# A change to a kernel

A Trainium2 kernel in raw Bass. Each change is traced through the code before it is run; then its result is given, and at the end why.

## The inputs

From the reference program:

~~~python
kernel_name = 'mk_xattn_ffn_d1_seqx_r8_068f8f'
~~~

The reference program's inputs, by name, type and shape:

~~~text
x: float32 [8, 128, 512]
ctx_4096: float32 [8, 128, 512]
L0_xattn_Wq: float32 [512, 4096]
L0_xattn_Wk: float32 [512, 512]
L0_xattn_Wv: float32 [512, 512]
L0_xattn_Wo: float32 [4096, 512]
L0_ffn_w_gate: float32 [1376, 512]
L0_ffn_w_up: float32 [1376, 512]
L0_ffn_w_down: float32 [512, 1376]
~~~

## The kernel

This version passes the check below. Parts that the changes do not touch are left out, as marked.

~~~python
from contextlib import ExitStack
import concourse.bass as bass
from concourse import mybir
F32 = mybir.dt.float32
F16 = mybir.dt.float16
I32 = mybir.dt.int32
ALU = mybir.AluOpType
ACT = mybir.ActivationFunctionType
AX = mybir.AxisListType
P = 128
B, T, H = 8, 128, 512
TOK = B * T
HC = H // P
NG, GH, D = 4, 8, 128
FF = 1376
FT = -(-FF // P)
BLK = 32
QUADS = 16
UNITS = 3 * FT
X_SCALE = 2.0 ** 6
W_SCALE = 2.0 ** 10
QKV_SCALE = 2.0 ** 6
P_SCALE = 2.0 ** 12
PROJ_OUT = QKV_SCALE / (X_SCALE * W_SCALE)
HEAD_OUT = QKV_SCALE / (P_SCALE * QKV_SCALE)
WO_OUT = 1.0 / (QKV_SCALE * W_SCALE)
SCORE = float(D) ** -0.5 / QKV_SCALE ** 2
QMAX = 65535.0
ROUND1 = 1.5 * 2.0 ** 23
SIG_STEPS = 65536.0
WMAX = 7.0
KB = 256
AHEAD = 2
Q_AHEAD = 6
STEPS = NG * QUADS
LATE = STEPS - Q_AHEAD
CAP = QMAX + 0.5 - 2.0 ** -6
SIG_TOP = 11.090339630053647
LOWEST = ((0, 4), (4, 8), (8, FT))
XQ_PIECES = [(0, 0, 256), (0, 256, 512)] + [(c, 0, 512) for c in range(1, HC)] + [(c, 512, 1024) for c in range(HC)]
OQ_PIECES = [(0, 0, 2), (0, 2, 5), (0, 5, FT)] + [(b, *span) for b in range(1, B) for span in ((0, 5), (5, FT))]
X2_AT = {60: (0, 1), 61: (2, 3), 62: (4, 5), 63: (6,)}
EXT_AT = {51: 0, 53: 1, 55: 2, 57: 3, 61: 4, 62: 5, 63: 6}
EARLY = 4
SLOT_OF = (8, 11, 15, 25)
WO_AT = (1, 2, 3, 4, 5, 6, 13, 14)
WQ_AT = (7, 8, 8, 9, 10, 10, 11, 11)
def units_at(t, stage):
    n = t - stage
    return (EARLY + n // 2,) if n >= 0 and n % 2 == 0 and EARLY + n // 2 < UNITS else ()
def units_in(slot, stage):
    return tuple(v for v, s in enumerate(SLOT_OF) if s + stage == slot)
def wo_at(t):
    g, k = t // QUADS, t % QUADS
    return tuple((g + 1) * GH + j for j in range(GH) if WO_AT[j] == k and g < NG - 1)
def wq_at(t):
    g, k = t // QUADS, t % QUADS
    return tuple((g + 1) * GH + j for j in range(GH) if WQ_AT[j] == k and g < NG - 1)
def build(nc, x, ctx_t, wq, wk, wv, wo, w_units, w_ready, out):
    stack = ExitStack()
    with stack:
        arena = stack.enter_context(nc.sbuf_tensor("arena", [P, 204 * KB], F32))
        def f32(kb, n):
            return arena[:, kb * KB:kb * KB + n]
        def f16(kb, n):
            return arena[:, kb * KB:kb * KB + n // 2].bitcast(F16)
        def small(name, shape, dt=F32):
            return stack.enter_context(nc.sbuf_tensor(name, shape, dt))
        def sem(name):
            return stack.enter_context(nc.semaphore(name))
# ... lines 71 to 74 left out
        wo_s = f16(112, 16384).rearrange("p (b r h n) -> p b r h n", b=2, r=2, h=GH)
# ... lines 76 to 79 left out
        o_s = f16(168, 1024).rearrange("p (r t) -> p r t", r=2)
# ... lines 81 to 105 left out
        nmax = small("nmax", [P, 4])
        psums = small("psums", [P, 2, 4])
        rsum = small("rsum", [P, 2, 4])
        mhalf = small("mhalf", [P, B])
        bn = small("bn", [P, B, 6])
        mv = small("mv", [P, B, 2])
        veps = small("veps", [P, B])
        rstd = small("rstd", [P, B])
        amax = small("amax", [P, 2, 16])
        wscale = small("wscale", [P, 2, 16])
        winv = small("winv", [P, 2, 16])
        stats = small("stats", [P, 5, 2, 2 * FT + 1])
        x_worst = small("x_worst", [P, 4])
        top = small("top", [P, 4])
        spare = small("spare", [P, 1])
        top_i = top[:, :].bitcast(I32)
        y_ext = small("y_ext", [P, B, 2])
        worst = small("worst", [P, 2])
        worst_all = small("worst_all", [P, 2])
        qc = small("qc", [P, 5, 12])
        QX, QG, QU, QP, QO = range(5)
        psum = stack.enter_context(nc.psum_tensor("bank", [P, 8, 512], F32))
        banks = [psum[:, i, :] for i in range(8)]
        SC, OB, YB, QB, WB = 0, 4, 5, 6, 7
        def UP_BANK(n):
            return (4 + n) % 8
        ctx_loaded = [sem(f"ctx_loaded{c}") for c in range(HC + 1)]
        wk_loaded = [sem(f"wk_loaded{c}") for c in range(HC)]
        wv_loaded, x_loaded = sem("wv_loaded"), [sem("x_loaded0"), sem("x_loaded1")]
        wq_loaded = [sem("wq_loaded0"), sem("wq_loaded1")]
        wo_loaded = [sem("wo_loaded0"), sem("wo_loaded1")]
        f_loaded, w_stored = sem("f_loaded"), [sem("w_stored0"), sem("w_stored1")]
        wg_loaded, wu_loaded, wd_loaded = sem("wg_loaded"), sem("wu_loaded"), sem("wd_loaded")
        stored = sem("stored")
        ident_set, mhalf_set, stats_set, warm_set = sem("ident_set"), sem("mhalf_set"), sem("stats_set"), sem("warm_set")
        src_hi, src_lo = sem("src_hi"), sem("src_lo")
        wk_hi, wk_lo, wv_hi, wv_lo = sem("wk_hi"), sem("wk_lo"), sem("wv_hi"), sem("wv_lo")
        kv_mm, kv_hi, kv_free = sem("kv_mm"), sem("kv_hi"), sem("kv_free")
        x_hi, x_lo, x_turned_in = sem("x_hi"), sem("x_lo"), [sem("x_turned_in0"), sem("x_turned_in1")]
        ln_stat, ln_mv = sem("ln_stat"), sem("ln_mv")
        ln_var, ln_rstd, ln_out = sem("ln_var"), sem("ln_rstd"), sem("ln_out")
        wq_hi, wq_lo, wo_hi, wo_lo = sem("wq_hi"), sem("wq_lo"), sem("wo_hi"), sem("wo_lo")
# ... lines 148 to 150 left out
        pv_mm, o_hi, o_lo = sem("pv_mm"), sem("o_hi"), sem("o_lo")
        wo_mm, y_add = sem("wo_mm"), sem("y_add")
# ... lines 153 to 155 left out
        ln2_stat, ln2_mv, ln2_var, ln2_rstd, ln2_out = (sem(n) for n in ("ln2_stat", "ln2_mv", "ln2_var", "ln2_rstd", "ln2_out"))
        x2_mm, x2_copied, y_ext_out, x2_stat = sem("x2_mm"), sem("x2_copied"), sem("y_ext_out"), sem("x2_stat")
# ... lines 158 to 178 left out
        def _(sp):
            for c in range(HC):
                sp.dma_start(wkv_raw[:, 0, c], wk_d[:, c]).then_inc(wk_loaded[c], 16)
                sp.dma_start(ctx_raw[:, c, 0:512], ctx_d[:, c, 0:512]).then_inc(ctx_loaded[c], 16)
            sp.dma_start(ctx_raw[:, :, 512:TOK], ctx_d[:, :, 512:TOK]).then_inc(ctx_loaded[HC], 16)
            for half in range(2):
                sp.dma_start(y[:, 4 * half:4 * half + 4, :], x_d[:, 4 * half:4 * half + 4, :]).then_inc(x_loaded[half], 16)
            sp.dma_start(wkv_raw[:, 1], wv_d).then_inc(wv_loaded, 16)
            def load_wq(n):
                if n >= 2:
                    sp.wait_ge(wq_lo, n - 1)
                sp.dma_start(wq_raw[:, n % 2], wq_d[:, :, n * D:(n + 1) * D]).then_inc(wq_loaded[n % 2], 16)
            def load_wo(n):
                if n >= 2:
                    sp.wait_ge(wo_lo, n - 1)
                sp.dma_start(wo_raw[:, n % 2], wo[n * D:(n + 1) * D, :]).then_inc(wo_loaded[n % 2], 16)
            def load_unit(v):
                if v >= 1:
                    sp.wait_ge(w_norm, v)
                sp.dma_start(f_raw, units_d[:, v, :]).then_inc(f_loaded, 16)
            def store_unit(v):
                sp.wait_ge(w_lo, v + 1)
                sp.dma_start(ready_d[:, v, :], f_out[:, v % 2].rearrange("p r n -> p (r n)")).then_inc(w_stored[v % 2], 16)
            def turn_x(b):
                sp.wait_ge(x_lo, b + 1)
                sp.dma_start_transpose(src_t[:, 5, :, :, b * P:(b + 1) * P].rearrange("p r c t -> p (r c) t"),
                                       x_16[:, b].rearrange("p r n -> p (r n)")).then_inc(x_turned_in[b // 4], 16)
            def turn_p(t):
                sp.wait_ge(p_lo, t + 1)
                sp.dma_start_transpose(pt_s[:, t % 2].rearrange("p r c (h t) -> p (r c h) t", h=4),
                                       p_16[:, t % 2].rearrange("p r n -> p (r n)")).then_inc(pt_loaded[t % 2], 16)
            def load_turned(dst, u, loaded):
                sp.dma_start_transpose(dst.rearrange("p r (c n) -> p (r c) n", n=P), w_ready[u]).then_inc(loaded, 16)
            for n in range(2):
                load_wq(n)
# ... lines 214 to 226 left out
            for t in range(STEPS):
# ... lines 228 to 236 left out
                if t % QUADS == 0 and t < STEPS - QUADS:
                    load_wo((t // QUADS + 1) * GH)
                    load_wo((t // QUADS + 1) * GH + 1)
                if t + 1 < STEPS:
                    turn_p(t + 1)
                for v in units_at(t, 1):
                    if v + 1 < UNITS:
                        load_unit(v + 1)
                if t == STEPS - QUADS + 1:
                    sp.wait_ge(pv_mm, STEPS - QUADS)
                    for j, s in enumerate(w_stored):
                        sp.wait_ge(s, 16 * ((2 * FT + 1 - j) // 2))
                if STEPS - QUADS + 1 <= t < STEPS - QUADS + 1 + FT:
                    u = t - (STEPS - QUADS + 1)
                    load_turned(wgu[:, u], u, wg_loaded)
                    load_turned(wgu[:, FT + u], FT + u, wu_loaded)
            for j, s in enumerate(w_stored):
                sp.wait_ge(s, 16 * ((UNITS + 1 - j) // 2))
            sp.wait_ge(wo_mm, STEPS)
            for u in range(FT):
                load_turned(wd_s[:, u], 2 * FT + u, wd_loaded)
            for b in range(B - 1):
                sp.wait_ge(y_ready, b + 1)
                sp.dma_start(out_d[:, b, :], y[:, b, :]).then_inc(stored, 16)
            for half in range(2):
                sp.wait_ge(y_ready, B + half)
                sp.dma_start(out_d[:, B - 1, half * 256:half * 256 + 256],
                             y[:, B - 1, half * 256:half * 256 + 256]).then_inc(stored, 16)
            sp.wait_ge(stored, 16 * (B + 1))
        @block.tensor
        def _(pe):
            def three(bank, a, b, chunks, start=True, stop=True):
                last = None
                for c in range(chunks):
                    for n, (i, j) in enumerate(((0, 0), (0, 1), (1, 0))):
                        last = nc.tensor.matmul(bank, a(i, c), b(j, c), start=start and c == 0 and n == 0,
                                                stop=stop and c == chunks - 1 and n == 2)
                return last
            def k_tile(slot, n, half, g):
                pe.wait_ge(kv_free, n)
                three(banks[g][:, :], lambda r, c: wkv_s[:, 0, r, c, g * D:(g + 1) * D],
                      lambda r, c: src_t[:, slot, r, c, half * 512:(half + 1) * 512], HC).then_inc(kv_mm, 1)
            def v_tile(slot, n, tile, j):
                pe.wait_ge(kv_free, n)
                three(banks[j][:, :], lambda r, c: src_t[:, slot, r, c, tile * P:(tile + 1) * P],
                      lambda r, c: wkv_s[:, 1, r, c, :], HC).then_inc(kv_mm, 1)
            def keep_warm(n):
                for _ in range(n):
                    nc.tensor.matmul(banks[OB][:, :], warm[:, 0:P], warm[:, :], start=True, stop=True)
            pe.wait_ge(warm_set, 1)
            keep_warm(10)
            pe.wait_ge(kv_free, NG)
            for c in range(HC):
                pe.wait_ge(wk_lo, c + 1)
                pe.wait_ge(src_lo, c + 1)
                for g in range(NG):
# ... lines 293 to 295 left out
                    if c == HC - 1:
                        mm.then_inc(kv_mm, 1)
            for g in range(NG):
                for pair in range(2):
                    pe.wait_ge(src_lo, HC + 1 + pair)
                    mm = three(banks[4 + g][:, :], lambda r, c: wkv_s[:, 0, r, 2 * pair + c, g * D:(g + 1) * D],
                               lambda r, c: src_t[:, 0, r, 2 * pair + c, 512:TOK], HC // 2, start=pair == 0, stop=pair == 1)
                mm.then_inc(kv_mm, 1)
            pe.wait_ge(wv_lo, 1)
            for b in range(B):
# ... lines 306 to 310 left out
            def q_head(f, i):
                h, pair = 2 * (f % 4) + i, f % QUADS // 4
                return three(banks[QB + f % 2][:, i * 256:i * 256 + 256],
                             lambda r, c: wq_s[:, r, c, h * D:(h + 1) * D],
                             lambda r, c: src_t[:, 5, r, c, pair * 256:(pair + 1) * 256], HC)
            def q_first(f):
                if f % QUADS < 4:
                    pe.wait_ge(wq_lo, f // QUADS * GH + 2 * (f % QUADS) + 2)
                if f >= 2:
                    pe.wait_ge(q_lo, f - 1)
                q_head(f, 0)
            def q_second(f):
                q_head(f, 1).then_inc(q_mm, 1)
            def scores(t):
# ... lines 325 to 328 left out
                for j in range(2):
                    if t >= 2:
                        pe.wait_ge(exp_out, 4 * t - 6 + 2 * j)
                    for hh in (2 * j, 2 * j + 1):
                        h = hq * 4 + hh
                        o = banks[SC + 2 * (t % 2) + j][:, (hh % 2) * 256:(hh % 2) * 256 + 256].rearrange("p (u t) -> p u t", u=2)
                        for n, (i, r) in enumerate(((0, 0), (0, 1), (1, 0))):
                            mm = nc.tensor.matmul(o, q_s[:, buf, i, h, (b % 2) * P:(b % 2) * P + P],
                                                  kv5[:, g + 1, r, :, b * P:(b + 1) * P], start=n == 0, stop=n == 2)
                mm.then_inc(sc_mm, 1)
            def head_out(t):
                g, b = t // QUADS, t % QUADS // 2
                if t == 0:
                    pe.wait_ge(kv_free, 35)
                pe.wait_ge(pt_loaded[t % 2], 16 * (t // 2 + 1))
                for c in range(2):
                    for n, (i, r) in enumerate(((0, 0), (0, 1), (1, 0))):
                        mm = nc.tensor.matmul(banks[OB][:, :], kv[:, g + 1, 2 + i, (c * B + b) * P:(c * B + b + 1) * P],
                                              pt_s[:, t % 2, r, c, :], start=c == 0 and n == 0, stop=c == 1 and n == 2)
                mm.then_inc(pv_mm, 1)
            def project(t):
                par, hq = t // QUADS % 2, t % 2
                if t == 0:
                    pe.wait_ge(kv_free, 36)
                if t % QUADS == 0:
                    pe.wait_ge(wo_lo, t // QUADS * GH + GH)
                if hq == 0 and t >= 2:
                    pe.wait_ge(y_add, t // 2)
                pe.wait_ge(o_hi, t + 1)
                for hh in range(4):
                    for r in range(2):
                        nc.tensor.matmul(banks[YB][:, :], o_s[:, 0, hh * P:(hh + 1) * P], wo_s[:, par, r, hq * 4 + hh, :],
                                         start=hq == 0 and hh == 0 and r == 0, stop=False)
                pe.wait_ge(o_lo, t + 1)
                for hh in range(4):
                    mm = nc.tensor.matmul(banks[YB][:, :], o_s[:, 1, hh * P:(hh + 1) * P], wo_s[:, par, 0, hq * 4 + hh, :],
                                          start=False, stop=hq == 1 and hh == 3)
                mm.then_inc(wo_mm, 1)
            def transpose_x2(b):
                if b == 0:
                    pe.wait_ge(ident_set, 2)
                pe.wait_ge(ln2_out, b + 1)
                if b >= 2:
                    pe.wait_ge(x2_copied, b - 1)
                for c in range(HC):
                    mm = nc.tensor.transpose(banks[QB + b % 2][:, c * P:(c + 1) * P], xln2[:, b, c * P:(c + 1) * P], ident[:, :])
                mm.then_inc(x2_mm, 1)
            def x_value_tile(i):
                if i >= 2:
                    pe.wait_ge(kv_free, 27 + i)
                three(banks[OB + i % 2][:, :], lambda r, c: src_t[:, 5, r, c, i * P:(i + 1) * P],
                      lambda r, c: wkv_s[:, 1, r, c, :], HC).then_inc(kv_mm, 1)
# ... lines 381 to 390 left out
                x_value_tile(i)
            for f in range(4, Q_AHEAD):
                q_first(f)
                q_second(f)
            for t in range(STEPS):
                f = t + Q_AHEAD
                if t + AHEAD < STEPS:
                    scores(t + AHEAD)
                if t >= 1:
                    project(t - 1)
                if f < STEPS:
                    q_first(f)
                head_out(t)
                if f < STEPS:
                    q_second(f)
                for b in X2_AT.get(t, ()):
                    transpose_x2(b)
            project(STEPS - 1)
            keep_warm(15)
            pe.wait_ge(worst_out, 1)
            nc.tensor.transpose(banks[SC][0:1, 0:P], worst[:, 0:1], ident[:, :])
            nc.tensor.transpose(banks[SC][0:1, P:2 * P], worst[:, 1:2], ident[:, :]).then_inc(x_turned, 1)
            pe.wait_ge(ones_set, 1)
            pe.wait_ge(x_top, 1)
            nc.tensor.matmul(banks[SC + 1][:, 0:2], ones[0:1, :], x_worst[0:1, 0:2], start=True, stop=True).then_inc(x_spread, 1)
            transpose_x2(B - 1)
            keep_warm(14)
            def ffn_part(m, th, t, c, bank):
                for n, (i, j) in enumerate(((0, 0), (0, 1), (1, 0))):
                    mm = nc.tensor.matmul(banks[bank][:, :], wgu[:, m * FT + t, i, c * P:(c + 1) * P],
                                          xq[:, j, c, th * 512:(th + 1) * 512],
                                          start=c == 0 and n == 0, stop=c == HC - 1 and n == 2)
                return mm
            def gate_tiles(th, first):
                for t in range(first, FT):
                    pe.wait_ge(g_free, th * FT + t + 1)
                    for c in range(HC):
                        mm = ffn_part(0, th, t, c, t % 4)
                    mm.then_inc(g_mm, 1)
            pe.wait_ge(wg_loaded, 16 * FT)
            for half in range(2):
                pe.wait_ge(xq_lo, half + 1)
                for t in range(3):
                    for n, (i, j) in enumerate(((0, 0), (0, 1), (1, 0))):
                        nc.tensor.matmul(banks[t][:, half * 256:half * 256 + 256], wgu[:, t, i, 0:P],
                                         xq[:, j, 0, half * 256:half * 256 + 256], start=half == 0 and n == 0, stop=False)
            for c in range(1, HC):
                pe.wait_ge(xq_lo, c + 2)
                for t in range(3):
                    mm = ffn_part(0, 0, t, c, t)
                    if c == HC - 1:
                        mm.then_inc(g_mm, 1)
            for c in range(HC):
                mm = ffn_part(0, 0, 3, c, 3)
            mm.then_inc(g_mm, 1)
            gate_tiles(0, 4)
            pe.wait_ge(g_free, FT + 1)
            for c in range(HC):
                pe.wait_ge(xq_lo, HC + c + 2)
                mm = ffn_part(0, 1, 0, c, 0)
            mm.then_inc(g_mm, 1)
            gate_tiles(1, 1)
            pe.wait_ge(wu_loaded, 16 * FT)
            for n in range(2 * FT):
# ... lines 455 to 458 left out
                if n < 2 * FT - 1:
                    for c in range(HC):
                        mm = ffn_part(1, n // FT, n % FT, c, UP_BANK(n))
                    mm.then_inc(u_mm, 1)
            for half in range(2):
                pe.wait_ge(u_free, 2 * FT + half - 8)
                for c in range(HC):
                    for n, (i, j) in enumerate(((0, 0), (0, 1), (1, 0))):
                        mm = nc.tensor.matmul(banks[UP_BANK(2 * FT - 1 + half)][:, 0:256],
                                              wgu[:, 2 * FT - 1, i, c * P:(c + 1) * P],
                                              xq[:, j, c, 512 + half * 256:768 + half * 256],
                                              start=c == 0 and n == 0, stop=c == HC - 1 and n == 2)
                mm.then_inc(u_mm, 1)
            pe.wait_ge(u_free, 2 * FT + 1)
            pe.wait_ge(worst_out, 5)
            keep_warm(10)
            pe.wait_ge(wd_loaded, 16 * FT)
            for b in range(B):
# ... lines 477 to 479 left out
                for k, (at, to) in enumerate(parts):
                    for t in range(FT):
# ... lines 482 to 484 left out
                        for m, (h, r) in enumerate(((0, 0), (0, 1), (1, 0))):
                            mm = nc.tensor.matmul(banks[b % 4 + 4 * k][:, at:to], oq[:, h, t, b * P:(b + 1) * P], wd_s[:, t, r, at:to],
                                                  start=t == 0 and m == 0, stop=t == FT - 1 and m == 2)
                    mm.then_inc(d_mm, 1)
        @block.scalar
        def _(act):
            def hi(dst, src, scale):
                return nc.scalar.activation(dst, src, ACT.Copy, scale=scale)
            def wq_upper(n):
                act.wait_ge(wq_loaded[n % 2], 16 * (n // 2 + 1))
                hi(wq_s[:, 0, :, n % GH * D:(n % GH + 1) * D], wq_raw[:, n % 2], W_SCALE).then_inc(wq_hi, 1)
            def wo_upper(n):
                act.wait_ge(wo_loaded[n % 2], 16 * (n // 2 + 1))
                hi(wo_s[:, n // GH % 2, 0, n % GH, :], wo_raw[:, n % 2], W_SCALE).then_inc(wo_hi, 1)
            def unit_hi(v):
                act.wait_ge(w_dq, v + 1)
                if v >= 2:
                    act.wait_ge(w_stored[v % 2], 16 * (v // 2))
                hi(f_out[:, v % 2, 0], f_w[:, v % 2], W_SCALE).then_inc(w_hi, 1)
            def k_hi(n, src, half, g, bank):
                act.wait_ge(kv_mm, n)
                at = half * 512 + src * TOK
                hi(kv[:, 1 + g, 0, at:at + 512], banks[bank][:, :], PROJ_OUT).then_inc(kv_hi, 1)
            def v_hi(n, col, bank):
                act.wait_ge(kv_mm, n)
                hi(kv[:, 1:5, 2, col:col + P], banks[bank][:, :].rearrange("p (g d) -> p g d", g=NG), PROJ_OUT).then_inc(kv_hi, 1)
            def x_upper(b):
                if b == 0:
                    act.wait_ge(wv_lo, 1)
                act.wait_ge(ln_out, b + 1)
                hi(x_16[:, b, 0, :], xln[:, b, :], 1.0).then_inc(x_hi, 1)
            def q_upper(f):
                act.wait_ge(q_mm, f + 1)
                head = 2 * (f % 4)
                hi(q_s[:, f // 4 % 2, 0, head:head + 2, :], banks[QB + f % 2][:, :].rearrange("p (h t) -> p h t", h=2),
                   PROJ_OUT).then_inc(q_hi, 1)
            def exps(t):
                if t >= 2:
                    act.wait_ge(p_lo, t - 1)
                act.wait_ge(max_out, t + 1)
                for hh in range(4):
                    bank = banks[SC + 2 * (t % 2) + hh // 2]
                    nc.scalar.activation(p_s[:, t % 2, :, hh, :],
                                         bank[:, (hh % 2) * 256:(hh % 2) * 256 + 256].rearrange("p (c t) -> p c t", c=2), ACT.Exp,
                                         bias=nmax[:, hh:hh + 1], scale=SCORE,
                                         accum_out=psums[:, t % 2, hh:hh + 1]).then_inc(exp_out, 1)
            def p_upper(t):
                act.wait_ge(norm_out, t + 1)
                hi(p_16[:, t % 2, 0, :], p_s[:, t % 2].rearrange("p c h t -> p (c h t)"), 1.0).then_inc(p_hi, 1)
            def copy_x2(b):
                act.wait_ge(x2_mm, b + 1)
                nc.scalar.activation(x2t[:, :, b * P:(b + 1) * P], banks[QB + b % 2][:, :].rearrange("p (c t) -> p c t", c=HC),
                                     ACT.Copy, scale=1.0).then_inc(x2_copied, 1)
# ... lines 538 to 601 left out
            def rounded(dst, src, q):
                return nc.scalar.activation(dst, src, ACT.Identity, scale=qc[:, q, 6:7], bias=qc[:, q, 7:8])
            act.wait_ge(x2_copied, 8)
            act.wait_ge(q_inv, 1)
            for c, first, end in XQ_PIECES:
                rounded(x2t_i[:, c, first:end], x2t[:, c, first:end], QX).then_inc(xq_round, 1)
            act.wait_ge(ident_set, 2)
            nc.scalar.activation(spare[:, :], ident[:, 0:1], ACT.Sigmoid)
            def gate_round(t):
                rounded(gate_i[:, t, :], gate[:, t, :], QG).then_inc(g_round, 1)
            act.wait_ge(q_inv, 2)
            rounded(top_i[:, 0:1], worst_all[:, 0:1], QG).then_inc(top_round, 1)
            gate_round(0)
            gate_round(1)
# ... lines 616 to 627 left out
            def p_rounded(t):
                rounded(gate_i[:, t, :], gate[:, t, :], QP).then_inc(p_round, 1)
# ... lines 630 to 637 left out
            def oq_half(i):
                b, first, end = OQ_PIECES[i]
                act.wait_ge(oq_round, i + 1)
                hi(oq[:, 0, first:end, b * P:(b + 1) * P], up_i[:, first:end, b * P:(b + 1) * P], 0.5).then_inc(oq_hi, 1)
# ... lines 642 to 650 left out
        def _(dve):
            def lo(dst, src, part, scale):
                return nc.vector.scalar_tensor_tensor(out=dst, in0=src, scalar=scale, in1=part, op0=ALU.mult, op1=ALU.subtract)
            chained = [0]
            def chain(instruction):
                chained[0] += 1
                instruction.then_inc(dve_chain, 1)
                dve.wait_ge(dve_chain, chained[0])
            dve.sem_inc(kv_free, 4)
            dve.sem_inc(g_free, 3)
            nc.vector.memset(mhalf[:, :], -0.5).then_inc(mhalf_set, 1)
            nc.vector.memset(stats[:, :, :, :], 0.0).then_inc(stats_set, 1)
            dve.wait_ge(stats_set, 1)
            def k_lo(n, src, half, g, bank):
                dve.wait_ge(kv_hi, n)
                at = half * 512 + src * TOK
                lo(kv[:, 1 + g, 1, at:at + 512], banks[bank][:, :], kv[:, 1 + g, 0, at:at + 512], PROJ_OUT).then_inc(kv_free, 1)
            def v_lo(n, col, bank):
                dve.wait_ge(kv_hi, n)
                lo(kv[:, 1:5, 3, col:col + P], banks[bank][:, :].rearrange("p (g d) -> p g d", g=NG),
                   kv[:, 1:5, 2, col:col + P], PROJ_OUT).then_inc(kv_free, 1)
            def wq_lower(n):
                dve.wait_ge(wq_hi, n + 1)
                at = slice(n % GH * D, (n % GH + 1) * D)
                lo(wq_s[:, 1, :, at], wq_raw[:, n % 2], wq_s[:, 0, :, at], W_SCALE).then_inc(wq_lo, 1)
            def wo_lower(n):
                dve.wait_ge(wo_hi, n + 1)
                par, j = n // GH % 2, n % GH
                lo(wo_s[:, par, 1, j, :], wo_raw[:, n % 2], wo_s[:, par, 0, j, :], W_SCALE).then_inc(wo_lo, 1)
            def q_lower(f):
                dve.wait_ge(q_hi, f + 1)
                buf, head = f // 4 % 2, 2 * (f % 4)
                lo(q_s[:, buf, 1, head:head + 2, :], banks[QB + f % 2][:, :].rearrange("p (h t) -> p h t", h=2),
                   q_s[:, buf, 0, head:head + 2, :], PROJ_OUT).then_inc(q_lo, 1)
            def maxima(t):
                dve.wait_ge(sc_mm, t + 1)
                s = SC + 2 * (t % 2)
                nc.vector.tensor_reduce(nraw[:, :], psum[:, s:s + 2, :].rearrange("p b (h t) -> p (b h) t", h=2),
                                        AX.X, ALU.max, negate=True).then_inc(nraw_out, 1)
                dve.wait_ge(nraw_out, t + 1)
                nc.vector.tensor_scalar(nmax[:, :], nraw[:, :], SCORE, None, ALU.mult).then_inc(max_out, 1)
            def p_lower(t):
                dve.wait_ge(p_hi, t + 1)
                lo(p_16[:, t % 2, 1, :], p_s[:, t % 2].rearrange("p c h t -> p (c h t)"), p_16[:, t % 2, 0, :], 1.0).then_inc(p_lo, 1)
            def reciprocals(t):
                dve.wait_ge(exp_out, 4 * t + 4)
                nc.vector.reciprocal(rsum[:, t % 2, :], psums[:, t % 2, :]).then_inc(rsum_out, 1)
            def unit_scales(v):
                s = v % 2
                dve.wait_ge(f_loaded, (v + 1) * 16)
                if v >= 2:
                    dve.wait_ge(w_dq, v - 1)
                nc.vector.tensor_reduce(amax[:, s, :], f_raw.rearrange("p (n k) -> p n k", k=BLK), AX.X, ALU.max,
                                        apply_absolute_value=True).then_inc(amax_out, 1)
                dve.wait_ge(amax_out, v + 1)
                nc.vector.tensor_scalar(wscale[:, s, :], amax[:, s, :], 1.0 / WMAX, 1e-12, ALU.mult, ALU.max).then_inc(wscale_fl, 1)
                dve.wait_ge(wscale_fl, v + 1)
                nc.vector.reciprocal(winv[:, s, :], wscale[:, s, :]).then_inc(wscale_out, 1)
            def unit_round(v):
                w = f_w[:, v % 2, :]
                dve.wait_ge(w_norm, v + 1)
                nc.vector.tensor_scalar(w, w, ROUND1, ROUND1 - WMAX - 1, ALU.add, ALU.max).then_inc(w_clip, 1)
                dve.wait_ge(w_clip, v + 1)
                nc.vector.tensor_scalar(w, w, ROUND1 + WMAX, ROUND1, ALU.min, ALU.subtract).then_inc(w_round, 1)
            def unit_lo(v):
                dve.wait_ge(w_hi, v + 1)
                lo(f_out[:, v % 2, 1], f_w[:, v % 2], f_out[:, v % 2, 0], W_SCALE).then_inc(w_lo, 1)
            def y_extremes(b):
                nc.vector.tensor_reduce(y_ext[:, b, 0:1], y[:, b, :], AX.X, ALU.max)
                nc.vector.tensor_reduce(y_ext[:, b, 1:2], y[:, b, :], AX.X, ALU.min).then_inc(y_ext_out, 1)
            def ln2_stats(b):
                dve.wait_ge(y_add, (NG - 1) * B + b + 1)
                nc.vector.bn_stats(bn[:, b, :], y[:, b, :]).then_inc(ln2_stat, 1)
                dve.wait_ge(ln2_stat, b + 1)
                nc.vector.bn_aggr(mv[:, b, :], bn[:, b, :]).then_inc(ln2_mv, 1)
                dve.wait_ge(ln2_mv, b + 1)
                nc.vector.tensor_scalar(veps[:, b:b + 1], mv[:, b, 1:2], 1e-5, None, ALU.add).then_inc(ln2_var, 1)
            def ln2_apply(b):
                dve.wait_ge(ln2_rstd, b + 1)
                nc.vector.tensor_scalar(xln2[:, b, :], y[:, b, :], mv[:, b, 0:1], rstd[:, b:b + 1], ALU.subtract, ALU.mult).then_inc(ln2_out, 1)
            def ln2_extremes(b):
                y_extremes(b)
                dve.wait_ge(ln2_rstd, b + 1)
                dve.wait_ge(y_ext_out, b + 1)
                nc.vector.tensor_scalar(stats[:, QX, :, b], y_ext[:, b, :], mv[:, b, 0:1], rstd[:, b:b + 1],
                                        ALU.subtract, ALU.mult).then_inc(x2_stat, 1)
            def add_y(t):
                b = t % QUADS // 2
                dve.wait_ge(wo_mm, t + 1)
                nc.vector.scalar_tensor_tensor(out=y[:, b, :], in0=banks[YB][:, :], scalar=WO_OUT, in1=y[:, b, :],
                                               op0=ALU.mult, op1=ALU.add).then_inc(y_add, 1)
            for c in range(HC):
                dve.wait_ge(wk_hi, c + 1)
                lo(wkv_s[:, 0, 1, c], wkv_raw[:, 0, c], wkv_s[:, 0, 0, c], W_SCALE).then_inc(wk_lo, 1)
                dve.wait_ge(src_hi, c + 1)
                lo(src_t[:, 0, 1, c, 0:512], ctx_raw[:, c, 0:512], src_t[:, 0, 0, c, 0:512], X_SCALE).then_inc(src_lo, 1)
            for c in range(0, HC, 2):
                dve.wait_ge(src_hi, HC + 1 + c // 2)
                lo(src_t[:, 0, 1, c:c + 2, 512:TOK], ctx_raw[:, c:c + 2, 512:TOK], src_t[:, 0, 0, c:c + 2, 512:TOK], X_SCALE).then_inc(src_lo, 1)
            def ln_apply(b):
                nc.vector.tensor_scalar(xln[:, b, :], y[:, b, :], mv[:, b, 0:1], rstd[:, b:b + 1],
                                        ALU.subtract, ALU.mult).then_inc(ln_out, 1)
            for slot in range(32):
                if slot == 24:
                    q_lower(0)
                    q_lower(1)
                    q_lower(2)
                    maxima(0)
                    reciprocals(0)
                    q_lower(3)
                if slot < 8:
                    k_lo(slot + 1, 0, slot // 4, slot % 4, slot)
                    if slot < 4:
                        dve.wait_ge(x_loaded[slot // 2], 16)
                        nc.vector.bn_stats(bn[:, 2 * slot, :], y[:, 2 * slot, :]).then_inc(ln_stat, 1)
                        nc.vector.bn_stats(bn[:, 2 * slot + 1, :], y[:, 2 * slot + 1, :]).then_inc(ln_stat, 1)
                    if slot == 3:
                        for b in range(B):
                            dve.wait_ge(ln_stat, b + 1)
                            nc.vector.bn_aggr(mv[:, b, :], bn[:, b, :]).then_inc(ln_mv, 1)
                        dve.wait_ge(ln_mv, B)
                        nc.vector.tensor_scalar(veps[:, :], mv[:, :, 1], 1e-5, X_SCALE ** -2, ALU.add, ALU.mult).then_inc(ln_var, 1)
                        dve.wait_ge(wv_hi, 1)
                        lo(wkv_s[:, 1, 1], wkv_raw[:, 1], wkv_s[:, 1, 0], W_SCALE).then_inc(wv_lo, 1)
# ... lines 775 to 801 left out
            for t in range(STEPS):
# ... lines 803 to 815 left out
                    unit_lo(v)
                for n in wo_at(t):
                    wo_lower(n)
                if t >= 2 and t % 2 == 0:
                    add_y(t - 1)
                if t + AHEAD < STEPS:
                    reciprocals(t + AHEAD)
                for n in wq_at(t):
                    wq_lower(n)
                if final and t % QUADS >= 2 and t % 2 == 0:
                    ln2_stats(t % QUADS // 2 - 1)
                dve.wait_ge(o_hi, t + 1)
                lo(o_s[:, 1, :], banks[OB][:, :], o_s[:, 0, :], HEAD_OUT).then_inc(o_lo, 1)
                if f < STEPS:
                    q_lower(f)
                if t in EXT_AT:
                    ln2_extremes(EXT_AT[t])
            nc.vector.memset(ones, 1.0).then_inc(ones_set, 1)
            add_y(STEPS - 1)
            ln2_stats(B - 1)
            ln2_extremes(B - 1)
            def worst_of(q, n):
                if q == QX:
                    nc.vector.tensor_reduce(worst[:, 0:1], stats[:, q, 0, 0:n + 1], AX.X, ALU.max)
                    red = nc.vector.tensor_reduce(worst[:, 1:2], stats[:, q, 1, 0:n + 1], AX.X, ALU.min, negate=True)
                elif q == QP:
                    nc.vector.tensor_scalar(worst[:, 0:1], stats[:, q, 0, 0:1], 0.0, None, ALU.max)
                    red = nc.vector.tensor_reduce(worst[:, 1:2], stats[:, q, 1, 0:n + 1], AX.X, ALU.max)
                else:
                    red = nc.vector.tensor_reduce(worst[:, :], stats[:, q, :, 0:n + 1], AX.X, ALU.max)
                red.then_inc(worst_out, 1)
            def quantiser(q, floor, sign=1.0):
                c, above, below = qc[:, q, :], worst_all[:, 0:1], worst_all[:, 1:2]
                chain(nc.vector.tensor_scalar(c[:, 2:3], above, below, floor, ALU.add, ALU.max))
                chain(nc.vector.reciprocal(c[:, 4:5], c[:, 2:3]))
                nc.vector.tensor_scalar(c[:, 6:7], c[:, 4:5], sign * QMAX, None, ALU.mult)
                chain(nc.vector.tensor_scalar(c[:, 8:9], c[:, 4:5], -QMAX, None, ALU.mult))
                nc.vector.tensor_scalar(c[:, 11:12], above, c[:, 8:9], None, ALU.mult)
                chain(nc.vector.tensor_scalar(c[:, 5:6], below, c[:, 8:9], ROUND1, ALU.mult, ALU.subtract))
                chain(nc.vector.tensor_scalar(c[:, 0:1], c[:, 5:6], ROUND1, c[:, 11:12], ALU.add, ALU.add))
                nc.vector.tensor_scalar(c[:, 7:8], c[:, 0:1], -CAP, CAP, ALU.min, ALU.add).then_inc(q_inv, 1)
            def scale_of(q, worth):
                chain(nc.vector.tensor_scalar(qc[:, q, 3:4], qc[:, q, 2:3], worth, 1.0 / QMAX, ALU.mult, ALU.mult))
            def floor_of(q, worth):
                chain(nc.vector.reciprocal(qc[:, q, 0:1], worth))
                chain(nc.vector.tensor_scalar(qc[:, q, 1:2], qc[:, q, 0:1], QMAX * 1e-12, None, ALU.mult))
            dve.wait_ge(x2_stat, B)
            worst_of(QX, B)
            ln2_apply(B - 1)
            dve.wait_ge(x_turned, 1)
            nc.vector.tensor_reduce(x_worst[0:1, 0:2], banks[SC][0:1, 0:2 * P].rearrange("p (n k) -> p n k", n=2),
                                    AX.X, ALU.max).then_inc(x_top, 1)
            dve.wait_ge(x_spread, 1)
            chain(nc.vector.tensor_copy(worst_all[:, :], banks[SC + 1][:, 0:2]))
            quantiser(QX, QMAX * 1e-12)
            scale_of(QX, 1.0)
            chain(nc.vector.tensor_scalar(qc[:, QX, 9:10], qc[:, QX, 3:4], 2.0 / W_SCALE, None, ALU.mult))
            for i, (c, first, end) in enumerate(XQ_PIECES):
                dve.wait_ge(xq_round, i + 1)
                nc.vector.tensor_scalar(xq[:, 0, c, first:end], x2t_i[:, c, first:end], 0.5, None, ALU.mult).then_inc(xq_hi, 1)
                dve.wait_ge(xq_hi, i + 1)
                lo(xq[:, 1, c, first:end], x2t_i[:, c, first:end], xq[:, 0, c, first:end], 0.5).then_inc(xq_lo, 1)
            floor_of(QG, qc[:, QX, 9:10])
            def evacuate_half(half):
                n = 2 * FT - 1
                part = banks[UP_BANK(n + half)][:, 0:256]
                dve.wait_ge(u_mm, n + half + 1)
                nc.vector.tensor_scalar(up[:, FT - 1, 512 + half * 256:768 + half * 256], part, 1.0, None,
                                        ALU.mult, ALU.max, accum_out=stats[:, QU, 0, n + half:n + half + 1])
                nc.vector.tensor_reduce(stats[:, QU, 1, n + half:n + half + 1], part, AX.X, ALU.min, negate=True).then_inc(u_free, 1)
            def evacuate(dst, q, n, bank, mm_sem, free_sem):
                th, t = n // FT, n % FT
                dve.wait_ge(mm_sem, n + 1)
                nc.vector.tensor_scalar(dst[:, t, th * 512:(th + 1) * 512], banks[bank][:, :], 1.0, None,
                                        ALU.mult, ALU.max, accum_out=stats[:, q, 0, n:n + 1])
                nc.vector.tensor_reduce(stats[:, q, 1, n:n + 1], banks[bank][:, :], AX.X, ALU.min, negate=True).then_inc(free_sem, 1)
            for n in range(2 * FT):
                evacuate(gate, QG, n, n % FT % 4, g_mm, g_free)
# ... lines 894 to 898 left out
            dve.wait_ge(top_round, 1)
            nc.vector.tensor_scalar(top[:, 1:2], top_i[:, 0:1], qc[:, QG, 3:4], SIG_TOP, ALU.mult, ALU.min).then_inc(top_arg, 1)
            def sigmoid_input(t):
                dve.wait_ge(g_round, t + 1)
                if t >= 4:
                    dve.wait_ge(gs_out, t - 3)
                nc.vector.tensor_scalar(sig[:, t % 4, :], gate_i[:, t, :], qc[:, QG, 3:4], SIG_TOP, ALU.mult, ALU.min).then_inc(g_arg, 1)
            def gate_product(t):
                dve.wait_ge(sig_round, t + 1)
                nc.vector.tensor_tensor_reduce(gate[:, t, :], sig_i[:, t % 4, :], gate_i[:, t, :], -1.0, 0.0,
                                               ALU.mult, ALU.max, stats[:, QP, 1, t:t + 1]).then_inc(gs_out, 1)
            sigmoid_input(0)
            chain(nc.vector.tensor_scalar(qc[:, QG, 10:11], qc[:, QG, 3:4], 1.0 / SIG_STEPS, None, ALU.mult))
            floor_of(QP, qc[:, QG, 10:11])
            for t in range(FT):
# ... lines 914 to 918 left out
                if t == 2:
                    dve.wait_ge(top_step, 2)
                    nc.vector.tensor_tensor(stats[:, QP, 0, 0:1], top_i[:, 3:4], top_i[:, 0:1], ALU.mult).then_inc(top_out, 1)
            gate_product(FT - 1)
            dve.wait_ge(top_out, 1)
# ... lines 924 to 940 left out
            def product(t, first, end, col, rounds):
                dve.wait_ge(u_round, rounds)
                return nc.vector.tensor_tensor_reduce(up[:, t, first:end], up_i[:, t, first:end], gate_i[:, t, first:end], 1.0, 0.0,
                                                      ALU.mult, ALU.max, stats[:, QO, 0, col:col + 1])
# ... lines 945 to 949 left out
            for k, (first, end) in enumerate(LOWEST):
                dve.wait_ge(o_prod, end)
                nc.vector.tensor_reduce(stats[:, QO, 1, k:k + 1], up[:, first:end, :], AX.XY, ALU.min, negate=True).then_inc(o_stat, 1)
            dve.wait_ge(o_stat, len(LOWEST))
            worst_of(QO, FT)
# ... lines 955 to 958 left out
            for i in range(len(OQ_PIECES) + 4):
                if i < len(OQ_PIECES):
                    b, first, end = OQ_PIECES[i]
                    cols = slice(b * P, (b + 1) * P)
                    dve.wait_ge(oq_hi, i + 1)
                    lo(oq[:, 1, first:end, cols], up_i[:, first:end, cols], oq[:, 0, first:end, cols], 0.5).then_inc(oq_lo, 1)
                if i >= 6 and i % 2 == 0:
                    d = (i - 6) // 2
                    parts = ((0, 512),) if d < B - 1 else ((0, 256), (256, 512))
                    for n, (at, to) in enumerate(parts):
                        dve.wait_ge(d_mm, d + n + 1)
                        nc.vector.scalar_tensor_tensor(out=y[:, d, at:to], in0=banks[d % 4 + 4 * n][:, at:to], scalar=qc[:, QO, 9:10],
                                                       in1=y[:, d, at:to], op0=ALU.mult, op1=ALU.add).then_inc(y_ready, 1)
        @block.gpsimd
        def _(pool):
# ... lines 974 to 978 left out
            def normalise(t):
                pool.wait_ge(rsum_out, t + 1)
                for hh in range(4):
                    done = nc.gpsimd.tensor_scalar(p_s[:, t % 2, :, hh, :], p_s[:, t % 2, :, hh, :], rsum[:, t % 2, hh:hh + 1], P_SCALE,
                                                   ALU.mult, ALU.mult)
                done.then_inc(norm_out, 1)
            def wq_upper(n):
                j = n % GH
                pool.wait_ge(q_mm, (n // GH - 1) * QUADS + 13 + j // 2)
                pool.wait_ge(wq_loaded[j % 2], 16 * (n // 2 + 1))
                nc.gpsimd.tensor_scalar(wq_s[:, 0, :, j * D:(j + 1) * D], wq_raw[:, j % 2], W_SCALE, 1.0,
                                        ALU.mult, ALU.mult).then_inc(wq_hi, 1)
            def blocks(ap):
                return ap.rearrange("p (n k) -> p n k", k=BLK)
            def spread(scales):
                return scales.unsqueeze(2).to_broadcast([P, H // BLK, BLK])
            def unit_normalise(v):
                s = v % 2
                pool.wait_ge(wscale_out, v + 1)
                if v >= 2:
                    pool.wait_ge(w_lo, v - 1)
                nc.gpsimd.tensor_tensor(blocks(f_w[:, s, :]), blocks(f_raw), spread(winv[:, s, :]), ALU.mult).then_inc(w_norm, 1)
            def unit_dequantise(v):
                w = blocks(f_w[:, v % 2, :])
                pool.wait_ge(w_round, v + 1)
                nc.gpsimd.tensor_tensor(w, w, spread(wscale[:, v % 2, :]), ALU.mult).then_inc(w_dq, 1)
            def ln2_root(b):
                pool.wait_ge(ln2_var, b + 1)
                nc.gpsimd.tensor_tensor(rstd[:, b:b + 1], veps[:, b:b + 1], mhalf[:, b:b + 1], ALU.pow).then_inc(ln2_rstd, 1)
            for slot in range(32):
# ... lines 1009 to 1036 left out
            def all_reduce(n):
                pool.wait_ge(worst_out, n)
                nc.gpsimd.partition_all_reduce(worst_all[:, :], worst[:, :], P, bass.bass_isa.ReduceOp.max).then_inc(worst_red, 1)
            for n in (2, 3, 4, 5):
                all_reduce(n)
def kernel(**inputs):
# ... lines 1043 to 1047 left out
    def padded(w, axis):
        width = [(0, 0), (0, 0)]
        width[axis] = (0, FT * P - FF)
        return _np.pad(w, width)
# ... lines 1052 to 1064 left out
    for name, a in laid_out.items():
        arrays[f"in_{name}"] = _np.ascontiguousarray(a)
        args.append(nc.dram_tensor(f"in_{name}", a.shape, _mybir.dt.from_np(a.dtype), kind="ExternalInput").ap())
    args.append(nc.dram_tensor("w_ready", (UNITS, P, 2 * H), F16, kind="Internal").ap())
    args.append(nc.dram_tensor("out_0", (B, T, H), F32, kind="ExternalOutput").ap())
# ... lines 1070 to 1073 left out
~~~

## The check

Each version is built for the chip and then run in the instruction-level simulator with its race detector on. The run must end, and the outputs must be finite and agree with the reference within bounds. A version can fail by a data race, a semaphore race, a deadlock, NaN or inf, wrong values, a read of memory that it has not written, or a refusal by the build. The simulator fills memory that was never written with NaN and refuses most reads of bytes that still belong to an earlier tile. The race detector takes semaphore waits and drains, with what follows from them, as order. Queue order serves between TensorE's matmuls and transposes, except in the row-tile case below; on another engine it does not order a compute instruction's write after an earlier compute instruction's read, whatever the distance. It also counts as data races, when nothing orders them, two engines on one PSUM bank and 32-partition quadrant, reads included; two matmuls from different row tiles of one tiling mode into one bank and quadrant; and two Pool instructions in which different Q7 cores both read or both write the same 16 partitions, the cores being counted from each operand's start partition. A wait on an engine's compute instruction covers its earlier compute instructions. Most reads of SBUF or PSUM bytes last written under another tensor's name are refused, padding included.

## Change 1, to the kernel above

~~~diff
--- before.py
+++ after.py
@@ -34,6 +34,7 @@
 Q_AHEAD = 6
 STEPS = NG * QUADS
 LATE = STEPS - Q_AHEAD
+LOWER = -3.0e38
 CAP = QMAX + 0.5 - 2.0 ** -6
 SIG_TOP = 11.090339630053647
 LOWEST = ((0, 4), (4, 8), (8, FT))
@@ -121,6 +122,8 @@
         top_i = top[:, :].bitcast(I32)
         y_ext = small("y_ext", [P, B, 2])
         worst = small("worst", [P, 2])
+        last_ext = small("last_ext", [P, 2, 2])
+        last_bn = small("last_bn", [P, 2, 6])
         worst_all = small("worst_all", [P, 2])
         qc = small("qc", [P, 5, 12])
         QX, QG, QU, QP, QO = range(5)
@@ -252,7 +255,7 @@
                     load_turned(wgu[:, FT + u], FT + u, wu_loaded)
             for j, s in enumerate(w_stored):
                 sp.wait_ge(s, 16 * ((UNITS + 1 - j) // 2))
-            sp.wait_ge(wo_mm, STEPS)
+            sp.wait_ge(wo_mm, STEPS + 1)
             for u in range(FT):
                 load_turned(wd_s[:, u], 2 * FT + u, wd_loaded)
             for b in range(B - 1):
@@ -355,6 +358,18 @@
                 if hq == 0 and t >= 2:
                     pe.wait_ge(y_add, t // 2)
                 pe.wait_ge(o_hi, t + 1)
+                if t == STEPS - 1:
+                    for at in (0, 256):
+                        for hh in range(4):
+                            for r in range(2):
+                                nc.tensor.matmul(banks[YB][:, at:at + 256], o_s[:, 0, hh * P:(hh + 1) * P],
+                                                 wo_s[:, par, r, hq * 4 + hh, at:at + 256], start=False, stop=False)
+                        pe.wait_ge(o_lo, t + 1)
+                        for hh in range(4):
+                            mm = nc.tensor.matmul(banks[YB][:, at:at + 256], o_s[:, 1, hh * P:(hh + 1) * P],
+                                                  wo_s[:, par, 0, hq * 4 + hh, at:at + 256], start=False, stop=at > 0 and hh == 3)
+                        mm.then_inc(wo_mm, 1)
+                    return
                 for hh in range(4):
                     for r in range(2):
                         nc.tensor.matmul(banks[YB][:, :], o_s[:, 0, hh * P:(hh + 1) * P], wo_s[:, par, r, hq * 4 + hh, :],
@@ -406,7 +421,7 @@
                 for b in X2_AT.get(t, ()):
                     transpose_x2(b)
             project(STEPS - 1)
-            keep_warm(15)
+            keep_warm(9)
             pe.wait_ge(worst_out, 1)
             nc.tensor.transpose(banks[SC][0:1, 0:P], worst[:, 0:1], ident[:, :])
             nc.tensor.transpose(banks[SC][0:1, P:2 * P], worst[:, 1:2], ident[:, :]).then_inc(x_turned, 1)
@@ -414,7 +429,7 @@
             pe.wait_ge(x_top, 1)
             nc.tensor.matmul(banks[SC + 1][:, 0:2], ones[0:1, :], x_worst[0:1, 0:2], start=True, stop=True).then_inc(x_spread, 1)
             transpose_x2(B - 1)
-            keep_warm(14)
+            keep_warm(12)
             def ffn_part(m, th, t, c, bank):
                 for n, (i, j) in enumerate(((0, 0), (0, 1), (1, 0))):
                     mm = nc.tensor.matmul(banks[bank][:, :], wgu[:, m * FT + t, i, c * P:(c + 1) * P],
@@ -737,8 +752,22 @@
             def add_y(t):
                 b = t % QUADS // 2
                 dve.wait_ge(wo_mm, t + 1)
-                nc.vector.scalar_tensor_tensor(out=y[:, b, :], in0=banks[YB][:, :], scalar=WO_OUT, in1=y[:, b, :],
-                                               op0=ALU.mult, op1=ALU.add).then_inc(y_add, 1)
+                if t == STEPS - QUADS - 1:
+                    nc.vector.scalar_tensor_tensor(out=y[:, b, :], in0=y[:, b, :], scalar=1.0 / WO_OUT, in1=banks[YB][:, :],
+                                                   op0=ALU.mult, op1=ALU.add).then_inc(y_add, 1)
+                else:
+                    nc.vector.scalar_tensor_tensor(out=y[:, b, :], in0=banks[YB][:, :], scalar=WO_OUT, in1=y[:, b, :],
+                                                   op0=ALU.mult, op1=ALU.add).then_inc(y_add, 1)
+            def last_half(half):
+                b, cols = B - 1, slice(half * 256, half * 256 + 256)
+                dve.wait_ge(wo_mm, STEPS + half)
+                nc.vector.tensor_tensor_reduce(y[:, b, cols], banks[YB][:, cols], y[:, b, cols], WO_OUT, LOWER,
+                                               ALU.add, ALU.max, last_ext[:, 0, half:half + 1]).then_inc(y_add, 1)
+                dve.wait_ge(y_add, NG * B + half)
+                nc.vector.bn_stats(last_bn[:, half, :], y[:, b, cols]).then_inc(ln2_stat, 1)
+            def last_lowest(half):
+                nc.vector.tensor_reduce(last_ext[:, 1, half:half + 1], y[:, B - 1, half * 256:half * 256 + 256], AX.X,
+                                        ALU.min).then_inc(y_ext_out, 1)
             for c in range(HC):
                 dve.wait_ge(wk_hi, c + 1)
                 lo(wkv_s[:, 0, 1, c], wkv_raw[:, 0, c], wkv_s[:, 0, 0, c], W_SCALE).then_inc(wk_lo, 1)
@@ -831,9 +860,18 @@
                 if t in EXT_AT:
                     ln2_extremes(EXT_AT[t])
             nc.vector.memset(ones, 1.0).then_inc(ones_set, 1)
-            add_y(STEPS - 1)
-            ln2_stats(B - 1)
-            ln2_extremes(B - 1)
+            last_half(0)
+            last_lowest(0)
+            last_half(1)
+            dve.wait_ge(ln2_stat, B + 1)
+            nc.vector.bn_aggr(mv[:, B - 1, :], last_bn[:, :, :].rearrange("p s n -> p (s n)")).then_inc(ln2_mv, 1)
+            dve.wait_ge(ln2_mv, B)
+            nc.vector.tensor_scalar(veps[:, B - 1:B], mv[:, B - 1, 1:2], 1e-5, None, ALU.add).then_inc(ln2_var, 1)
+            last_lowest(1)
+            dve.wait_ge(ln2_rstd, B)
+            dve.wait_ge(y_ext_out, B + 1)
+            nc.vector.tensor_scalar(stats[:, QX, :, B - 1:B + 1], last_ext[:, :, :], mv[:, B - 1, 0:1], rstd[:, B - 1:B],
+                                    ALU.subtract, ALU.mult).then_inc(x2_stat, 1)
             def worst_of(q, n):
                 if q == QX:
                     nc.vector.tensor_reduce(worst[:, 0:1], stats[:, q, 0, 0:n + 1], AX.X, ALU.max)
@@ -846,6 +884,8 @@
                 red.then_inc(worst_out, 1)
             def quantiser(q, floor, sign=1.0):
                 c, above, below = qc[:, q, :], worst_all[:, 0:1], worst_all[:, 1:2]
+                if q == QX:
+                    above, below = banks[SC + 1][:, 0:1], banks[SC + 1][:, 1:2]
                 chain(nc.vector.tensor_scalar(c[:, 2:3], above, below, floor, ALU.add, ALU.max))
                 chain(nc.vector.reciprocal(c[:, 4:5], c[:, 2:3]))
                 nc.vector.tensor_scalar(c[:, 6:7], c[:, 4:5], sign * QMAX, None, ALU.mult)
@@ -860,13 +900,12 @@
                 chain(nc.vector.reciprocal(qc[:, q, 0:1], worth))
                 chain(nc.vector.tensor_scalar(qc[:, q, 1:2], qc[:, q, 0:1], QMAX * 1e-12, None, ALU.mult))
             dve.wait_ge(x2_stat, B)
-            worst_of(QX, B)
+            worst_of(QX, B + 1)
             ln2_apply(B - 1)
             dve.wait_ge(x_turned, 1)
             nc.vector.tensor_reduce(x_worst[0:1, 0:2], banks[SC][0:1, 0:2 * P].rearrange("p (n k) -> p n k", n=2),
                                     AX.X, ALU.max).then_inc(x_top, 1)
             dve.wait_ge(x_spread, 1)
-            chain(nc.vector.tensor_copy(worst_all[:, :], banks[SC + 1][:, 0:2]))
             quantiser(QX, QMAX * 1e-12)
             scale_of(QX, 1.0)
             chain(nc.vector.tensor_scalar(qc[:, QX, 9:10], qc[:, QX, 3:4], 2.0 / W_SCALE, None, ALU.mult))
~~~

### Trace

1. The hunks in order.
- `LOWER = -3.0e38`: a new constant.
- `last_ext` [P,2,2] and `last_bn` [P,2,6]: new small fp32 SBUF tensors.
- SP: the wait before the `wd_s` loads goes from `wo_mm >= 64` to `>= 65`.
- `project(63)`: split into column halves 0:256 and 256:512 of `banks[YB]` (bank 5), each with its own `wo_mm` increment.
- `keep_warm` counts 15 to 9 and 14 to 12, bank `OB` (4).
- `add_y(47)`: operands swapped, scalar `1.0 / WO_OUT`; new `last_half` and `last_lowest` touch bank 5, `y[:, 7]`, `wo_mm`, `y_add`, `ln2_stat`, `y_ext_out`.
- DVE tail: `add_y(63)`, `ln2_stats(7)`, `ln2_extremes(7)` replaced by the half-wise sequence; `stats[:, QX, :, 7:9]` written.
- `quantiser(QX)`: `above` and `below` read from `banks[SC + 1]` (bank 1).
- `worst_of(QX, 9)`; the copy of bank 1 into `worst_all` is removed.

2. The count of `wo_mm`. STEPS = 4 x 16 = 64. `project(0)` leaves 1, `project(31)` leaves 32, `project(62)` leaves 63. In `project(63)` the pass `at = 0` ends in `mm.then_inc(wo_mm, 1)`, giving 64, and the pass `at = 256` gives 65. SP waits for 65, which is reached and is the last projection matmul, so the `wd_s` loads still follow every read of `wo_s` and `o_s`. `add_y(61)` waits for 62, unchanged.

3. Accumulation in bank 5. `project(62)` has hq = 0 and opens the group with `start=hq == 0 and hh == 0 and r == 0` over `banks[YB][:, :]`, all 512 columns and 128 partitions. Do the half-width matmuls with `start=False` add? The Trainium skill, page "PSUM — Partial Sum Buffer", states that such a matmul adds where the written bit is set, and `project(62)` set it on every column. No other group starts in bank 5 in between: `head_out` uses 4, `transpose_x2` uses 6 and 7. With par = 63 // 16 % 2 = 1 and heads 4 to 7, each half gets the three products of the old code. The sums are right.

4. Who touches bank 5 at the end? PE:
- half 0: 8 matmuls, `pe.wait_ge(o_lo, 64)`, 4 matmuls, `wo_mm` = 64;
- half 1: 8 matmuls into `banks[YB][:, 256:512]`, `pe.wait_ge(o_lo, 64)` already met, 4 matmuls, `wo_mm` = 65.

DVE: `last_half(0)` runs `dve.wait_ge(wo_mm, STEPS + half)` with value 64, then `tensor_tensor_reduce(y[:, b, cols], banks[YB][:, cols], ...)` reads columns 0:256 of bank 5 on all four quadrants.

5. Is that read ordered against the twelve matmuls of half 1? The read follows only increment 64, which precedes half 1. For the reverse order PE would need a wait on something that follows the read. The waits inside `project(63)` are `o_hi >= 64` and `o_lo >= 64`; the wait `pe.wait_ge(y_add, t // 2)` is guarded by `hq == 0`, and t = 63 has hq = 1. The `o_lo` increment 64 comes from the loop trip t = 63 on DVE, ahead of `last_half(0)` in program order. The next PE wait behind the read is `worst_out >= 1`, after both halves. So neither order exists. Do the disjoint columns save it? `psum` is [P, 8, 512] fp32, so 512 columns are one 2 KiB bank. The same page of the Trainium skill warns that a different address in the same bank and quadrant still collides, and the check counts two engines on one bank and quadrant as a race. This is a data race between a TensorE write and a VectorE read of bank 5, and the missing order does not depend on the schedule.

6. `last_half(1)` waits for `wo_mm >= 65`, after the last matmul into bank 5, so that read is ordered. `keep_warm(9)` writes bank 4 after the wait `o_lo >= 64`, which covers the last read of that bank.

7. The rescaled `add_y`. STEPS - QUADS - 1 = 47: group 2, b = 15 // 2 = 7. It is called at t = 48 and writes y x 2^16 + bank, since WO_OUT = 2^-16. Row 7 is next touched by `last_half`, where (bank + y) x WO_OUT restores the scale if the argument is a multiplier after `ALU.add`. `product` passes 1.0 and `gate_product` passes -1.0 in that place, followed by a start value for `ALU.max`, which fits. `ln2_stats` and `ln2_extremes` in the loop reach only b = 0 to 6. One tensor input sits in PSUM in each form, which is legal. `LOWER` is finite in fp32, whose limit is about 3.4e38.

8. DVE counts in the tail.
- `y_add`: `add_y` runs for t = 1, 3, ..., 61, giving 31. `last_half(0)` gives 32 and waits NG x B + 0 = 32; `last_half(1)` gives 33 and waits 33.
- `ln2_stat`: 7 from the loop, then 8 and 9; the wait is B + 1 = 9, so `bn_aggr` reads both rows of `last_bn` after they are written.
- `ln2_mv`: 8, wait 8. `ln2_var`: 8, which `ln2_root(7)` needs; its call is in left-out lines.
- `y_ext_out`: 7 from `EXT_AT`, then 8 and 9; the wait is 9. That wait also covers the earlier accumulator writes to `last_ext[:, 0, :]`.
- `last_lowest(0)` reads `y[:, 7, 0:256]` after the wait `y_add >= 32`; `last_lowest(1)` after `y_add >= 33`.
- `x2_stat`: 7 + 1 = 8, wait B.
Every wait value is reached, so no hang arises here.

9. Shapes. `stats[:, QX, :, 7:9]` is [P,2,2], matching `last_ext`; row 0 holds maxima and row 1 minima. `worst_of(QX, 9)` reads columns 0:10 of 23; column 9 holds the zero from `memset(stats...)`, as column 8 did before. All four entries of `last_ext` are written under that name first. `bn_aggr` now takes 12 values per partition; the Trainium skill does not say how it treats two groups.

10. `quantiser(QX)` on bank 1. `dve.wait_ge(x_spread, 1)` precedes the first read. The first instruction has one PSUM tensor input and one PSUM pointer scalar; by the PSUM page pointer scalars do not count against the one-input limit. Can PE overwrite bank 1 too early? The gate matmuls into `banks[t]` wait `xq_lo >= 1`, incremented on DVE after `xq_round`, which follows `q_inv`, which follows the bank reads. `transpose_x2(7)` uses bank 7 and `keep_warm(12)` bank 4. The removed copy carried only its own `chain` wait. `worst_all` is next read after `act.wait_ge(q_inv, 2)`, and its writer is `all_reduce(2)`; the wait on `worst_red` lies in left-out lines.

11. Weighing. The build-time questions, the 12-value `bn_aggr` and the PSUM pointer scalars, show no printed rule broken. Counts, shapes and scales close. A fault stands that is certain on every schedule: the read of `banks[YB][:, 0:256]` after `wo_mm >= 64` is unordered against the matmuls into columns 256:512 of the same bank and quadrants. The run should stop there with a data race, before any output is compared.

Verdict before the run: it fails with a data race (chance of passing: 4 in 100).

### Result

The version failed with a data race.

~~~text
PsumBankConflict: PSUM bank conflict (core 0): DVE READ(bank) and the earlier PE WRITE(bank) both use PSUM bank 5, partitions 0-31, and nothing orders them: the earlier instruction is PE instruction #3888 and engine DVE is only synchronized with PE instructions through #3878.
Prior Instruction I-4931 :  PE Matmult out=[dt.float32@bank_set+2816:[[4096, 128], [1, 256]]] in=[dt.float16@arena_set+68352:[[104448, 128], [1, 256]], dt.float16@arena_set+86656:[[104448, 128], [1, 128]]] start_tensor_calc=False stop_tensor_calc=False tile_size=(128, 128) tile_position=(0, 0) 
Current Instruction I-8784 : DVE TENSOR_TENSOR_REDUCE_ADD_MAX wait:S[wo_mm]>=64 out=[dt.float32@arena_set+51712:[[52224, 128], [1, 256]], dt.float32@last_ext_set:[[4, 128], [1, 1]]] in=[dt.float32@bank_set+2560:[[4096, 128], [1, 256]], dt.float32@arena_set+51712:[[52224, 128], [1, 256]], -300000000000000000000000000000000000000, 0.0000152587890625] isa_opcode=174 verify=True op_name=TENSOR_TENSOR_REDUCE_ADD_MAX rd1_en=True subdim=0 shape=CustomDveShape.TTSS imm2=0.0 row=1 perf_max=0 stateful=False 
~~~

## Trying a fix

Step 5 found it: DVE I-8784, under `wo_mm` >= 64, reads bank 5 columns 0:256 while PE #3888 writes from element 2816, column 256. #3878 is the last covered. Half 1 needs its own bank from `project(62)` on, which keeps the overlap; waiting for 65 would discard it.

~~~diff
--- before.py
+++ after.py
@@ -359,15 +359,17 @@
                     pe.wait_ge(y_add, t // 2)
                 pe.wait_ge(o_hi, t + 1)
-                if t == STEPS - 1:
-                    for at in (0, 256):
+                if t >= STEPS - 2:
+                    for at, bank in ((0, YB), (256, SC)):
                         for hh in range(4):
                             for r in range(2):
-                                nc.tensor.matmul(banks[YB][:, at:at + 256], o_s[:, 0, hh * P:(hh + 1) * P],
-                                                 wo_s[:, par, r, hq * 4 + hh, at:at + 256], start=False, stop=False)
+                                nc.tensor.matmul(banks[bank][:, at:at + 256], o_s[:, 0, hh * P:(hh + 1) * P],
+                                                 wo_s[:, par, r, hq * 4 + hh, at:at + 256],
+                                                 start=hq == 0 and hh == 0 and r == 0, stop=False)
                         pe.wait_ge(o_lo, t + 1)
                         for hh in range(4):
-                            mm = nc.tensor.matmul(banks[YB][:, at:at + 256], o_s[:, 1, hh * P:(hh + 1) * P],
-                                                  wo_s[:, par, 0, hq * 4 + hh, at:at + 256], start=False, stop=at > 0 and hh == 3)
-                        mm.then_inc(wo_mm, 1)
+                            mm = nc.tensor.matmul(banks[bank][:, at:at + 256], o_s[:, 1, hh * P:(hh + 1) * P],
+                                                  wo_s[:, par, 0, hq * 4 + hh, at:at + 256], start=False, stop=hq == 1 and hh == 3)
+                        if hq == 1 or at > 0:
+                            mm.then_inc(wo_mm, 1)
                     return
                 for hh in range(4):
@@ -762,5 +764,5 @@
                 b, cols = B - 1, slice(half * 256, half * 256 + 256)
                 dve.wait_ge(wo_mm, STEPS + half)
-                nc.vector.tensor_tensor_reduce(y[:, b, cols], banks[YB][:, cols], y[:, b, cols], WO_OUT, LOWER,
+                nc.vector.tensor_tensor_reduce(y[:, b, cols], banks[SC if half else YB][:, cols], y[:, b, cols], WO_OUT, LOWER,
                                                ALU.add, ALU.max, last_ext[:, 0, half:half + 1]).then_inc(y_add, 1)
                 dve.wait_ge(y_add, NG * B + half)
~~~

Half 1 now fills bank 0 while DVE reads bank 5. `head_out(62)` waits for `pt_loaded`, behind `p_lo` 63 and `exps(62)`, so bank 0 is free before `project(62)`; its next writer waits for `worst_out`. `wo_mm` still goes 63, 64, 65, and each half opens its own group. The risks are the scale after `ALU.add`, the 12-value `bn_aggr` and the PSUM pointer scalar, which the race hid; none contradicts a printed line. Chance of passing: 85 in 100.

The patched version passed the check.

The pass confirms that separate banks end the conflict; the patched version was not run on a chip. The patch cures the fault: half 1 has bank 0 to itself while DVE reads bank 5, so the overlap that the change wanted stays. It gives up only the full-width matmuls of `project(62)`. The other hunks passed along with it, and no run tested one of them alone. That bank 0 is free before `project(62)` follows from the waits printed in `turn_p`, `p_lower`, `p_upper`, `normalise` and `reciprocals`, but the calls of `exps`, `p_upper`, `normalise` and `p_lower` are in left-out lines.

## Why change 1 failed

The deciding rule, in the check and on the Trainium skill's page "PSUM — Partial Sum Buffer", is that two engines may not use one bank and quadrant at once, even at disjoint columns. In the original kernel `add_y(63)` waited for the same 64, but that increment sat on the last projection matmul into bank 5.

On a chip the output would be at risk: by that page such a collision raises `PSUM_COLLISION` and colliding reads mostly return wrong data (not run on hardware).

The trace in hindsight. Step 5 decided it. Three statements elsewhere are false, without weight for the verdict. Step 6 calls the matmul behind `wo_mm` = 65 the last into bank 5, but it is only the last projection matmul, since `UP_BANK(1)` is bank 5 again. It likewise calls the read behind `o_lo` = 64 the last of bank 4, but `UP_BANK(0)` is bank 4, and its result must be read later. Step 10 places the next read of `worst_all` after `act.wait_ge(q_inv, 2)`, but by the printed `quantiser` its second call on VectorE reads `worst_all` before it raises `q_inv` to 2. Step 8 (the call of `ln2_root(7)`) and step 10 (the `worst_red` wait) rested on left-out lines, and step 7 inferred the scale argument of `tensor_tensor_reduce` from other calls. The build accepted the 12-value `bn_aggr` and the PSUM pointer scalars. The patched version keeps those lines and the rescaled `add_y(47)` unchanged, and its outputs agreed with the reference within bounds, which settles their values in the simulator only. The trace named no second fault, and none showed.

To carry over. When a matmul group is split by columns so that VectorE can read the first part early, check whether the parts share one 2 KiB PSUM bank: if they do, every TensorE write to that bank and quadrant must be ordered before the read or after it, or the later part needs a bank of its own.
